# Reordering the end of the projection phase: final linear-term products and copies, output of the last row pair, and the waits ahead of the first gathers

A Trainium2 kernel in raw Bass, reviewed for correctness before it was run.

## The reference

~~~python
import numpy as np
import jax
import jax.numpy as jnp
def _softmax(x, axis=-1):
    return jax.nn.softmax(x, axis=axis)
def _gelu(x):
    return jax.nn.gelu(x, approximate=True)
def _silu(x):
    return jax.nn.silu(x)
def _sigmoid(x):
    return jax.nn.sigmoid(x)
def _layernorm(x, axis=-1, eps=1e-05):
    m = jnp.mean(x, axis=axis, keepdims=True)
    v = jnp.var(x, axis=axis, keepdims=True)
    return (x - m) / jnp.sqrt(v + eps)
def _scatter_add(tgt, idx, src, axis=0):
    return tgt.at[idx].add(src)
def _segment_sum(src, seg, n):
    return jax.ops.segment_sum(src, seg, n)
kernel_name = 'mk_gnn_ffn_d1_gnn_r8_1947c7'
def setup_inputs(seed: int=0):
    np.random.seed(seed)
    _w = jnp.asarray
    def _rec_inputs():
        import jax
        import jax.numpy as jnp
        _gk = jax.random.key(seed)
        x = -6.415e-05 + 1 * jax.random.normal(jax.random.fold_in(_gk, 1), (2500, 512), jnp.float32)
        src = jax.random.randint(jax.random.fold_in(_gk, 2), (40000,), 0, 2500, jnp.int32)
        dst = jax.random.randint(jax.random.fold_in(_gk, 3), (40000,), 0, 2500, jnp.int32)
        _o = jnp.argsort(dst, stable=True)
        src = src[_o]
        dst = dst[_o]
        return (x, src, dst)
    x, src, dst = _rec_inputs()
    def _L0_gnn_setup():
        import jax, jax.numpy as jnp
        import numpy as np
        N = 2500
        E = 40000
        F_IN = 512
        HEADS = 8
        D = 64
        ALPHA = 0.2
        EPS = 1e-16
        def _gat_forward(x, edge_index, W_e, W_r, a):
            src = edge_index[0]
            dst = edge_index[1]
            h_e = jnp.einsum('nf,hfd->hnd', x, W_e)
            h_r = jnp.einsum('nf,hfd->hnd', x, W_r)
            a_src, a_dst, a_dif, a_abs, a_prd = jnp.split(a, 5, axis=1)
            s_src = jnp.einsum('hnd,hd->hn', h_e, a_src)[:, src]
            s_dst = jnp.einsum('hnd,hd->hn', h_e, a_dst)[:, dst]
            hr_src = h_r[:, src]
            hr_dst = h_r[:, dst]
            diff = hr_dst - hr_src
            score = s_src + s_dst + jnp.einsum('hed,hd->he', diff, a_dif) + jnp.einsum('hed,hd->he', jnp.abs(diff), a_abs) + jnp.einsum('hed,hd->he', hr_src * hr_dst, a_prd)
            alpha = jax.nn.leaky_relu(score, negative_slope=ALPHA)
            alpha_t = alpha.T
            m = jax.ops.segment_max(alpha_t, src, num_segments=N)
            ex = jnp.exp(alpha_t - m[src])
            denom = jax.ops.segment_sum(ex, src, num_segments=N)[src]
            att = ex / (denom + EPS)
            msg = att[:, :, None] * jnp.transpose(h_e[:, dst], (1, 0, 2))
            out = jax.ops.segment_sum(msg, src, num_segments=N)
            return out.reshape(N, HEADS * D)
        key = jax.random.key(seed)
        k1, k2, k3, k4, k5 = jax.random.split(key, 5)
        x = jax.random.normal(k1, (N, F_IN), dtype=jnp.float32)
        edge_index = jax.random.randint(k2, (2, E), 0, N, dtype=jnp.int64)
        s_w = np.sqrt(2.0 / (F_IN + D))
        W_e = jax.random.normal(k3, (HEADS, F_IN, D), dtype=jnp.float32) * s_w
        W_r = jax.random.normal(k4, (HEADS, F_IN, D), dtype=jnp.float32) * s_w
        s_a = np.sqrt(2.0 / (1 + 5 * D))
        a = jax.random.normal(k5, (HEADS, 5 * D), dtype=jnp.float32) * s_a
        return {'x': x, 'edge_index': edge_index, 'W_e': W_e, 'W_r': W_r, 'a': a}
    _L0_gnn_all = _L0_gnn_setup()
    _L0_gnn_in = {k: v for k, v in _L0_gnn_all.items() if k in ('W_e', 'W_r', 'a')}
    del _L0_gnn_all
    def _L0_ffn_setup():
        import jax, jax.numpy as jnp
        import numpy as np
        B, L, D, H, E, K = (8, 1024, 512, 256, 8, 2)
        SCALE = 0.02
        key = jax.random.key(seed)
        ks = jax.random.split(key, 6)
        return {'x': jax.random.normal(ks[0], (B, L, D), dtype=jnp.float32), 'Wg': jax.random.normal(ks[1], (D, E), dtype=jnp.float32) * SCALE, 'W1': jax.random.normal(ks[2], (E, D, H), dtype=jnp.float32) * SCALE, 'b1': jax.random.normal(ks[3], (E, H), dtype=jnp.float32) * SCALE, 'W2': jax.random.normal(ks[4], (E, H, D), dtype=jnp.float32) * SCALE, 'b2': jax.random.normal(ks[5], (E, D), dtype=jnp.float32) * SCALE}
    _L0_ffn_all = _L0_ffn_setup()
    _L0_ffn_in = {k: v for k, v in _L0_ffn_all.items() if k in ('Wg', 'W1', 'b1', 'W2', 'b2')}
    del _L0_ffn_all
    return {'x': x, 'src': src, 'dst': dst, 'L0_gnn_W_e': _L0_gnn_in['W_e'], 'L0_gnn_W_r': _L0_gnn_in['W_r'], 'L0_gnn_a': _L0_gnn_in['a'], 'L0_ffn_Wg': _L0_ffn_in['Wg'], 'L0_ffn_W1': _L0_ffn_in['W1'], 'L0_ffn_b1': _L0_ffn_in['b1'], 'L0_ffn_W2': _L0_ffn_in['W2'], 'L0_ffn_b2': _L0_ffn_in['b2']}
def reference(x, src, dst, L0_gnn_W_e, L0_gnn_W_r, L0_gnn_a, L0_ffn_Wg, L0_ffn_W1, L0_ffn_b1, L0_ffn_W2, L0_ffn_b2):
    import jax
    import jax.numpy as jnp
    def _L0_gnn_ref(x, edge_index, W_e, W_r, a):
        import jax, jax.numpy as jnp
        import numpy as np
        N = 2500
        E = 40000
        F_IN = 512
        HEADS = 8
        D = 64
        ALPHA = 0.2
        EPS = 1e-16
        def _gat_forward(x, edge_index, W_e, W_r, a):
            src = edge_index[0]
            dst = edge_index[1]
            h_e = jnp.einsum('nf,hfd->hnd', x, W_e)
            h_r = jnp.einsum('nf,hfd->hnd', x, W_r)
            a_src, a_dst, a_dif, a_abs, a_prd = jnp.split(a, 5, axis=1)
            s_src = jnp.einsum('hnd,hd->hn', h_e, a_src)[:, src]
            s_dst = jnp.einsum('hnd,hd->hn', h_e, a_dst)[:, dst]
            hr_src = h_r[:, src]
            hr_dst = h_r[:, dst]
            diff = hr_dst - hr_src
            score = s_src + s_dst + jnp.einsum('hed,hd->he', diff, a_dif) + jnp.einsum('hed,hd->he', jnp.abs(diff), a_abs) + jnp.einsum('hed,hd->he', hr_src * hr_dst, a_prd)
            alpha = jax.nn.leaky_relu(score, negative_slope=ALPHA)
            alpha_t = alpha.T
            m = jax.ops.segment_max(alpha_t, src, num_segments=N)
            ex = jnp.exp(alpha_t - m[src])
            denom = jax.ops.segment_sum(ex, src, num_segments=N)[src]
            att = ex / (denom + EPS)
            msg = att[:, :, None] * jnp.transpose(h_e[:, dst], (1, 0, 2))
            out = jax.ops.segment_sum(msg, src, num_segments=N)
            return out.reshape(N, HEADS * D)
        return _gat_forward(x, edge_index, W_e, W_r, a)
    def _L0_ffn_ref(x, Wg, W1, b1, W2, b2):
        import jax, jax.numpy as jnp
        import numpy as np
        B, L, D, H, E, K = (8, 1024, 512, 256, 8, 2)
        SCALE = 0.02
        b, l, d = x.shape
        xt = x.reshape(-1, d)
        T = xt.shape[0]
        gate = jax.nn.softmax(xt @ Wg, axis=-1)
        topv, topi = jax.lax.top_k(gate, K)
        topv = topv / (jnp.sum(topv, axis=-1, keepdims=True) + 1e-06)
        scores = jnp.zeros((T, E), dtype=xt.dtype).at[jnp.arange(T)[:, None], topi].set(topv)
        out = jnp.zeros_like(xt)
        for e in range(E):
            h = jax.nn.gelu(xt @ W1[e] + b1[e], approximate=False)
            ye = h @ W2[e] + b2[e]
            out = out + ye * scores[:, e:e + 1]
        return out.reshape(b, l, d)
    edge_index = jnp.stack([src, dst])
    x = x + _L0_gnn_ref(_layernorm(x, axis=-1), edge_index, L0_gnn_W_e, L0_gnn_W_r, L0_gnn_a)
    x = x + _L0_ffn_ref(_layernorm(x, axis=-1)[None], L0_ffn_Wg, L0_ffn_W1, L0_ffn_b1, L0_ffn_W2, L0_ffn_b2)[0]
    return x
_drawn_inputs = setup_inputs
def setup_inputs(seed=0):
    import zlib
    import numpy as np
    out = dict(_drawn_inputs(seed))
    spreads = {}
    factors = {'L0_ffn_b1': 25.5, 'L0_ffn_b2': 4.487}
    for name, (base, spread) in spreads.items():
        noise = np.random.default_rng([zlib.crc32(name.encode()), seed]).standard_normal(out[name].shape)
        drawn = base * np.exp(spread * noise) if base else spread * noise
        out[name] = jnp.asarray(drawn.astype(out[name].dtype))
    for name, factor in factors.items():
        out[name] = (out[name] * factor).astype(out[name].dtype)
    return out
~~~

## The kernel before

This version passed the check below.

Parts that the change does not touch are left out, as marked.

~~~python
from contextlib import ExitStack
import concourse.bass as bass
from concourse import mybir
F32 = mybir.dt.float32
BF16 = mybir.dt.bfloat16
I32 = mybir.dt.int32
U32 = mybir.dt.uint32
ALU = mybir.AluOpType
ACT = mybir.ActivationFunctionType
AX_X = mybir.AxisListType.X
P = 128
N = 2500
F = 512
NB = -(-N // P)
TAIL = N - (NB - 1) * P
HEADS = 8
D = F // HEADS
CH = F // P
E = 40000
EROWS = 80
EC = E // EROWS
Q = 336
GT = 4
G = Q // GT
STRIPS = 14
TG = G // STRIPS
SQ = Q // STRIPS
L = SQ * P
LC = GT * P
TW = F + HEADS
RADIX = 4096
PAD = RADIX - 1
TOP = (NB * P - 1) * RADIX + PAD
SLOPE = 0.2
EPS = 1e-5
BIG = 1.0e30
EXPERTS = 8
HID = 256
HCH = HID // P
NT = (2 * N + EXPERTS * (P - 1)) // P
STAT_ENDS = (8, 15, NB)
STAT_PARTS = (slice(0, 4), slice(4, 12), slice(12, NB))
RING, FLAT, LRING, SOON = 5, 3, 4, 1
ORDER = [(tg, st) for tg in range(TG) for st in range(STRIPS)]
KEY_TURNS = ((16, "r", 0), (16, "e", 2), (18, "r", 0), (18, "e", 3))
assert EROWS * EC == E and Q * P >= E + (NB - 1) * (P - 1) and STRIPS * TG == G and EROWS <= 96 and EC <= F
AHEAD = 6
HOME = GT * TW + F
WIDE_AT = (GT - 1) * TW
ROWS_ROOM = 2 * CH * LC * 2 + (RING - FLAT) * HOME
MSG_ORDER = [(TG - 1 - n // STRIPS, n % STRIPS) for n in range(G)]
# ... lines 52 to 59 left out
class Space:
    def __init__(self, nc, ctx):
        self.nc, self.ctx = nc, ctx
    def sb(self, name, shape, dt=F32):
        return self.ctx.enter_context(self.nc.sbuf_tensor(name, shape, dt))
    def ps(self, name, shape, dt=F32):
        return self.ctx.enter_context(self.nc.psum_tensor(name, shape, dt))
# ... lines 67 to 84 left out
def project_and_sort(nc, k, sem, x, src, dst, we, wr, a, table_d, both_d, he_d, local_d):
    x_sb, hrs = k["x_sb"], k["hrs"]
    XB, SB, XT, AR = 6, 6, 4, 4
    with ExitStack() as ctx:
# ... lines 89 to 102 left out
        xt = part_of(3).rearrange("p (r c n) -> p r c n", r=XT, c=CH)
        row = k["rows"][:, 4 * CH * F:4 * CH * F + XB * TW].rearrange("p (r w) -> p r w", r=XB)
        xn = k["rows"][:, 4 * CH * F + XB * TW:4 * CH * F + XB * TW + 2 * F].rearrange("p (r f) -> p r f", r=2)
        he = s.sb("he", [P, 2, F])
        sq = s.sb("sq", [P, SB, HEADS, D])
        own = s.sb("own", [P, 2, HEADS])
        lin_sb = s.sb("lin_sb", [P, XB, 2 * HEADS])
        lin_src = s.sb("lin_src", [P, NB, HEADS])
        lin_rest = s.sb("lin_rest", [P, NB, HEADS])
# ... lines 112 to 125 left out
        window = s.sb("window", [P, 64], BF16)
        minus_bf = s.sb("minus_bf", [P, P], BF16)
        key = [s.sb(f"key{j}", [P, F]) for j in range(2)]
        turn_in = s.sb("key_turn_in", [P, F])
        segment = number
        spare = prod[:, :, :, :].rearrange("p c h d -> p (c h d)")
        whole, part = spare[:, 0:F].bitcast(I32), spare[:, F:2 * F].bitcast(I32)
        is_pad, whole_b = spare[:, 2 * F:3 * F], spare[:, 3 * F:3 * F + Q].bitcast(I32)
        number_i = turn_in[:, :].bitcast(I32)
        part_b = key[0][:, :].bitcast(I32)[:, 0:Q]
        t_ps = s.ps("t_ps", [P, 2, F])
        r_ps = s.ps("r_ps", [P, 2, F])
        e_ps = s.ps("e_ps", [P, 2, F])
        l_ps = s.ps("l_ps", [P, F])
        k_ps = s.ps("k_ps", [P, F])
        xin = [sem(f"x_in{c}") for c in range(5)]
        wrin, wein, ain = sem("w_r_in"), sem("w_e_in"), sem("a_in")
        lines_made, ident_made, number_made, window_made, made = sem("lines_made"), sem("ident_made"), sem("number_made"), sem("window_made"), sem("constants_made")
        stats, rready, rdone, normed = sem("stats"), sem("var_ready"), sem("root_done"), sem("norm_ready")
        linr, xn_ready, tp, xt_ready = sem("lin_ready"), sem("xn_ready"), sem("x_turned"), sem("xt_ready")
        hr_done, he_done, lin_done = sem("hr_done"), sem("he_done"), sem("lin_done")
        he_ready, hi_ready, mid_ready, lo_ready, lin_ready = sem("he_ready"), sem("hi_ready"), sem("mid_ready"), sem("lo_ready"), sem("lin_copied")
        less_hi, less_mid, row_ready = sem("hi_taken"), sem("mid_taken"), sem("row_ready")
        row_out = [sem(f"row_out{j}") for j in range(XB // 2)]
        he_out = [sem(f"he_out{j}") for j in range(2)]
        loaded, tail_clear = sem("edges_loaded"), sem("tail_clear")
        over, tallied = sem("above_ready"), sem("blocks_tallied")
        key_out, key_turned = sem("key_out"), sem("key_turned")
        rawin, local_out = sem("raw_a_in"), sem("locals_out")
        extracted = k["extracted"] = sem("keys_extracted")
        def on_sync(sp):
            sp.dma_start(src_i[:, :], src.rearrange("(p t) -> p t", t=EC)).then_inc(loaded, 16)
            sp.dma_start(dst_i[:, :], dst.rearrange("(p t) -> p t", t=EC)).then_inc(loaded, 16)
            load_x = lambda c: sp.dma_start(x_sb[:, 4 * c:4 * c + 4, :],
                                            x[512 * c:512 * (c + 1), :].rearrange("(b p) f -> p b f", p=P)).then_inc(xin[c], 16)
            load_x(0)
            for c in range(CH):
                sp.dma_start(w_r[:, c, :].rearrange("p (h d) -> p h d", h=HEADS),
                             wr[:, c * P:(c + 1) * P, :].rearrange("h p d -> p h d")).then_inc(wrin, 16)
            for c in range(CH):
                sp.dma_start(w_e[:, c, :].rearrange("p (h d) -> p h d", h=HEADS),
                             we[:, c * P:(c + 1) * P, :].rearrange("h p d -> p h d")).then_inc(wein, 16)
            load_x(1)
            load_x(2)
            load_x(3)
            sp.dma_start(x_sb[:, 16:NB - 1, :],
                         x[2048:(NB - 1) * P, :].rearrange("(b p) f -> p b f", p=P)).then_inc(xin[4], 16)
            sp.wait_ge(tail_clear, 1)
            sp.dma_start(x_sb[0:TAIL, NB - 1, :], x[(NB - 1) * P:N, :]).then_inc(xin[4], 16)
            for half in range(2):
                for n, piece in enumerate((3, 4)):
                    sp.dma_start(k["raw_a"][half * D:(half + 1) * D, n, :],
                                 a.rearrange("(c t) f -> f c t", t=2)[piece * D:(piece + 1) * D, :, half],
                                 allow_slow_non_contiguous=True).then_inc(rawin, 16)
            for b in range(NB):
                sp.wait_ge(he_ready, b + 1)
                sp.dma_start(he_d[b * P:(b + 1) * P, :], he[:, b % 2, :]).then_inc(he_out[b % 2], 16)
                sp.dma_start(both_d[b * P:(b + 1) * P, TW:], he[:, b % 2, :]).then_inc(he_out[b % 2], 16)
            sp.wait_ge(extracted, 2)
            sp.dma_start(local_d[:, :], k["local_rows"][0:G, :]).then_inc(local_out, 16)
            for j in range(2):
                sp.wait_ge(he_out[j], 2 * 16 * NB // 2)
            sp.wait_ge(xn_ready, NB)
            sp.wait_ge(local_out, 16)
            for n in range(LRING):
                tg, st = ORDER[n]
                sp.dma_start(k["spread"][:, n, :], local_d[st * TG + tg, :].partition_broadcast(P)).then_inc(k["locals_in"][n], 16)
        def on_gpsimd(pool):
            link = Chain(made).on(pool)
            pool.iota(line_i[:, :], pattern=[[0, 8]], base=0, channel_multiplier=1).then_inc(lines_made, 1)
            link(pool.iota(edge_i[:, :], pattern=[[-P, NB]], base=0, channel_multiplier=0))
            pool.tensor_scalar(edge[:, :], edge_i[:, :], 0.5, None, ALU.add).then_inc(lines_made, 1)
            link(pool.memset(window[:, :], 0.0))
            link(pool.memset(window[:, 31:32], 1.0))
            pool.memset(window[:, 32:33], -1.0).then_inc(window_made, 1)
            link(pool.memset(k["ident"][:, :], 0.0))
            pool.affine_select(out=k["ident"][:, :], in_=k["ident"][:, :], compare_op=ALU.not_equal,
                               fill=1.0, base=0, pattern=[[-1, P]], channel_multiplier=1).then_inc(ident_made, 1)
            pool.memset(x_sb[:, NB - 1, :], 0.0).then_inc(tail_clear, 1)
            link(pool.iota(number_i, pattern=[[1, F]], base=0, channel_multiplier=0))
            pool.tensor_copy(number[:, :], number_i).then_inc(number_made, 1)
            pool.wait_ge(number_made, 1)
            pool.tensor_copy(k["iota"][:, :], number_i[:, 0:P]).then_inc(number_made, 1)
            pool.wait_ge(ident_made, 1)
            link(pool.tensor_scalar(minus_bf[:, :], k["ident"][:, :], -1.0, None, ALU.mult))
            pool.nop().then_inc(ident_made, 1)
            link(pool.tensor_copy(k["ident_bf"][:, :], k["ident"][:, :]))
            link(pool.memset(shift[:, :], 0.0))
            link(pool.affine_select(out=shift[:, :], in_=shift[:, :], compare_op=ALU.not_equal,
                                    fill=1.0, base=1, pattern=[[-1, P]], channel_multiplier=1))
            link(pool.memset(k["heads"][:, :], 0.0))
            link(pool.memset(k["heads"][0:D, 30:31], 1.0))
            link(pool.memset(k["heads"][D:P, 31:32], 1.0))
            link(pool.memset(k["cin"][:, :, :, :, :], 0.0))
            pool.wait_ge(rawin, 64)
            link(pool.tensor_scalar(k["raw_a"][:, 1, :], k["raw_a"][:, 1, :], -0.5, None, ALU.mult))
            link(pool.memset(k["pick"][:, :, :, :, :], 0.0))
            for t in range(TG + 1):
                link(pool.affine_select(out=k["pick"][:, t, :, 0:STRIPS, :], in_=k["pick"][:, t, :, 0:STRIPS, :],
                                        compare_op=ALU.not_equal, fill=1.0, base=-t,
                                        pattern=[[0, CH], [-TG, STRIPS], [0, 2]], channel_multiplier=1))
            pool.nop().then_inc(ident_made, 1)
            for b in range(0, NB, 2):
                pool.wait_ge(row_ready, b // 2 + 1)
                j = b % XB
                pool.dma_start(table_d[b * P:(b + 2) * P, :].rearrange("(t p) w -> p t w", p=P), row[:, j:j + 2, :]).then_inc(row_out[j // 2], 16)
                pool.dma_start(both_d[b * P:(b + 2) * P, 0:TW].rearrange("(t p) w -> p t w", p=P), row[:, j:j + 2, :]).then_inc(row_out[j // 2], 16)
            for j in range(XB // 2):
                pool.wait_ge(row_out[j], 2 * 16 * len(range(j, NB // 2, XB // 2)))
            pool.wait_ge(xn_ready, NB)
            pool.wait_ge(extracted, 1)
            for j in range(2):
                pool.wait_ge(he_out[j], 2 * 16 * NB // 2)
            for n in range(SOON):
                tg, st = ORDER[n]
                q = (st * TG + tg) * GT
                for t in range(GT):
                    wide = t == GT - 1
                    pool.indirect_dma_start(k["gd"][:, n, t * TW:HOME if wide else (t + 1) * TW], None, both_d if wide else table_d,
                                            bass.IndirectOffsetOnAxis(ap=k["target"][:, q + t:q + t + 1], axis=0)).then_inc(k["rows_in"][n], 16)
        def on_scalar(act):
            act.dma_start(a_all[:, :, 0:3 * D], a[:, 0:3 * D].partition_broadcast(P)).then_inc(ain, 16)
            act.dma_start(a_all[:, :, 3 * D:], a[:, 4 * D:].partition_broadcast(P)).then_inc(ain, 16)
            act.wait_ge(lines_made, 2)
            act.activation(root[0:1, 0:1], edge[0:1, 0:1], ACT.Sqrt).then_inc(rdone, 1)
            def tally(t):
                if t == 0:
                    act.wait_ge(loaded, 32)
                if t >= AR:
                    act.wait_ge(tallied, t - AR + 1)
                act.activation(above[:, t % AR, :], src_i[:, :], ACT.Sign, bias=edge[0:EROWS, t:t + 1]).then_inc(over, 1)
            def take_root(n):
                act.wait_ge(rready, n + 1)
                act.activation(root[:, STAT_PARTS[n]], var[:, STAT_PARTS[n]], ACT.Sqrt).then_inc(rdone, 1)
            def normalise(b):
                act.wait_ge(normed, 1 + sum(b >= cols.start for cols in STAT_PARTS[1:]))
                if b >= 2:
                    act.wait_ge(tp, b - 1)
                act.activation(xn[:, b % 2, :], x_sb[:, b, :], ACT.Identity, bias=move[:, b:b + 1],
                               scale=rstd[:, b:b + 1]).then_inc(xn_ready, 1)
            def turned(b):
                act.wait_ge(tp, b + 1)
                if b >= XT:
                    act.wait_ge(lin_done, b - XT + 1)
                act.copy(xt[:, b % XT, :, :], t_ps[:, b % 2, :].rearrange("p (c n) -> p c n", c=CH)).then_inc(xt_ready, 1)
            def keep_rows(b):
                j = b % 2
                act.wait_ge(hr_done, b + 1)
                if b >= XB:
                    act.wait_ge(row_out[b % XB // 2], 2 * 16 * (b // XB))
                act.copy(row[:, b % XB, 0:F], r_ps[:, j, :])
                if b >= SB:
                    act.wait_ge(row_ready, (b - SB) // 2 + 1)
                act.activation(sq[:, b % SB, :, :].rearrange("p h d -> p (h d)"), r_ps[:, j, :], ACT.Square)
                act.copy(hrs[:, b, 0, :], r_ps[:, j, :]).then_inc(hi_ready, 1)
            def keep_he(b):
                j = b % 2
                act.wait_ge(he_done, b + 1)
                if b >= 2:
                    act.wait_ge(he_out[j], 2 * 16 * (b // 2))
                act.copy(he[:, j, :], e_ps[:, j, :]).then_inc(he_ready, 1)
            def keep_mid(b):
                act.wait_ge(less_hi, b + 1)
                act.copy(hrs[:, b, 1, :], r_ps[:, b % 2, :]).then_inc(mid_ready, 1)
            def keep_lo(b):
                act.wait_ge(less_mid, b + 1)
                act.copy(hrs[:, b, 2, :], r_ps[:, b % 2, :]).then_inc(lo_ready, 1)
            def keep_lin(b):
                act.wait_ge(lin_done, b + 1)
                act.copy(lin_sb[:, b % XB, :], l_ps[:, 0:2 * HEADS]).then_inc(lin_ready, 1)
            for t in range(8):
                tally(t)
            take_root(0)
            for t in range(8, 14):
                tally(t)
            normalise(0)
            normalise(1)
            turned(0)
            for t in range(14, NB):
                tally(t)
            for b in range(NB):
                if b == 1:
                    take_root(1)
                if b == 5:
                    take_root(2)
                if b + 2 < NB:
                    normalise(b + 2)
                if b + 1 < NB:
                    turned(b + 1)
                keep_rows(b)
                if b >= 1:
                    keep_lo(b - 1)
                keep_he(b)
                if b >= 2:
                    keep_lin(b - 2)
                keep_mid(b)
            keep_lo(NB - 1)
            keep_lin(NB - 2)
            keep_lin(NB - 1)
        def on_tensor(pe):
            def turn(b):
                pe.wait_ge(xn_ready, b + 1)
                if b >= 2:
                    pe.wait_ge(xt_ready, b - 1)
                for c in range(CH):
                    last = pe.transpose(t_ps[:, b % 2, c * P:(c + 1) * P], xn[:, b % 2, c * P:(c + 1) * P], k["ident"][:, :])
                last.then_inc(tp, 1)
            def project_r(b):
                pe.wait_ge(xt_ready, b + 1)
                if b >= 2:
                    pe.wait_ge(lo_ready, b - 1)
                for c in range(CH):
                    if b == 0:
                        pe.wait_ge(wrin, 16 * CH)
                    done = pe.matmul(r_ps[:, b % 2, :], xt[:, b % XT, c, :], w_r[:, c, :], start=(c == 0), stop=(c == CH - 1))
                    if c == CH - 1:
                        done.then_inc(hr_done, 1)
                    key_point(b, "r", c)
            def project_e(b):
                if b >= 2:
                    pe.wait_ge(he_ready, b - 1)
                if b == 0:
                    pe.wait_ge(wein, 16 * CH)
                for c in range(CH):
# ... lines 350 to 352 left out
                    key_point(b, "e", c)
            def project_lin(b):
                pe.wait_ge(linr, 1)
                if b >= 1:
# ... lines 357 to 368 left out
            def count_blocks(lo_t, hi_t):
                for t in range(lo_t, hi_t):
                    pe.wait_ge(over, t + 1)
                    pe.matmul(k_ps[96:P, 0:EC], window[0:EROWS, 32 - t:64 - t], above[:, t % AR, :],
                              start=(t == 0), stop=(t == NB - 1), tile_position=(0, 96)).then_inc(tallied, 1)
            def turn_key(n):
                pe.wait_ge(key_out, n + 1)
                for c in range(CH):
                    last = pe.transpose(k_ps[:, c * P:(c + 1) * P], turn_in[:, c * P:(c + 1) * P], k["ident"][:, :])
                last.then_inc(key_turned, 1)
            def key_point(b, product, c):
                if (b, product, c) in KEY_TURNS:
                    turn_key(KEY_TURNS.index((b, product, c)))
            pe.wait_ge(window_made, 1)
            count_blocks(0, 14)
            pe.wait_ge(ident_made, 2)
            turn(0)
            count_blocks(14, NB)
            for b in range(NB):
                if b + 1 < NB:
                    turn(b + 1)
                project_r(b)
                if b >= 1:
                    take_mid(b - 1)
                project_e(b)
                take_hi(b)
                if b >= 2:
                    project_lin(b - 2)
            take_mid(NB - 1)
            project_lin(NB - 2)
            project_lin(NB - 1)
            turn_key(4)
            pe.wait_ge(key_out, 6)
            pe.matmul(k_ps[:, 0:1], shift[:, :], segment[:, F - 1:F], start=True, stop=True).then_inc(key_turned, 1)
        def on_vector(dve):
            link = k["dve_chain"].on(dve)
            mark = k["dve_chain"].mark
            at = [0]
            def prepare(n, first):
                cols = STAT_PARTS[n]
                if first:
                    for b in range(cols.start, cols.stop):
                        if b % 4 == 0:
                            dve.wait_ge(xin[b // 4], 16 if b < 16 else 32)
                        dve.bn_stats(st[:, b, :], x_sb[:, b, :]).then_inc(stats, 1)
                    dve.wait_ge(stats, 2 * cols.start + len(range(cols.start, cols.stop)))
                    for b in range(cols.start, cols.stop):
                        dve.bn_aggr(mv[:, b, :], st[:, b, :]).then_inc(stats, 1)
                    dve.wait_ge(stats, 2 * cols.stop)
                    dve.tensor_scalar(var[:, cols], mv[:, cols, 1], EPS, None, ALU.add).then_inc(rready, 1)
                else:
                    dve.wait_ge(rdone, n + 2)
                    settle_roots(dve, link, mv[:, cols, 0], var[:, cols], root[:, cols], rstd[:, cols],
                                 move[:, cols]).then_inc(normed, 1)
            def weigh():
# ... lines 424 to 434 left out
            def finish(i):
# ... lines 436 to 440 left out
                dve.wait_ge(lin_ready, b + 2)
                terms = lin_sb[:, b % XB:b % XB + 2, :]
                mark(dve.tensor_tensor(lin_src[:, b:b + 2, :], terms[:, :, 0:HEADS], own[:, :, :], ALU.add))
                dve.tensor_tensor(row[:, b % XB:b % XB + 2, F:TW], terms[:, :, HEADS:], own[:, :, :], ALU.add).then_inc(row_ready, 1)
                dve.wait_ge(row_ready, i + 1)
            def exchange(h, mirror=False, out=None):
                had = key[at[0]]
# ... lines 448 to 451 left out
                low, high = pairs(had)[:, :, 0, :], pairs(had)[:, :, 1, :]
                to = (lambda ap: ap[:, :, ::-1]) if mirror and h > 1 else (lambda ap: ap)
                mark(dve.tensor_tensor(pairs(out)[:, :, 0, :], low, to(high), ALU.min))
                link(dve.tensor_tensor(pairs(out)[:, :, 1, :], high, to(low), ALU.max))
# ... lines 456 to 459 left out
            def merge_inside(out=None):
                for e in range(8, -1, -1):
                    exchange(1 << e, out=out if e == 0 else None)
            def turn_squares():
                had = key[at[0]]
# ... lines 465 to 546 left out
            for m in (6, 7):
                sign_for(m, out=turn_in)
                come_back(2 * m - 12)
                for e in range(m - 1, -1, -1):
                    exchange(1 << e, out=turn_in if e == 0 else None)
                come_back(2 * m - 11)
                merge_inside(out=turn_in if m == 7 else None)
                if m == 6:
                    finish(7)
# ... lines 556 to 587 left out
def score_edges(nc, k, sem, a, table_d, both_d, local_d, he_d, early_d):
    PICK_AT, LEAD_AT = 2, 2 + TG + 1
    hrs, lins, att = k["hrs"], k["lins"], k["att"]
    raw, heads, cin = k["raw_a"], k["heads"], k["cin"]
    with ExitStack() as ctx:
# ... lines 593 to 595 left out
        gd_more = k["rows"][:, 2 * half:].rearrange("p (r w) -> p r w", w=HOME)
        home_of = lambda n: k["gd"][:, n % RING, :] if n % RING < FLAT else gd_more[:, n % RING - FLAT, :]
        rows_of = lambda n: home_of(n)[:, 0:GT * TW].rearrange("p (t w) -> p t w", w=TW)
        spread = k["spread"]
        hot = s.sb("hot_t", [P, 2, LC], BF16)
# ... lines 601 to 631 left out
        def on_sync(sp):
            def keep_early(n):
                tg, st = order[n]
                lo = (st * TG + tg) * P
                sp.wait_ge(got[n % RING], 16 * GT * (n // RING + 1))
                sp.dma_start(early_d[lo:lo + P, :], home_of(n)[:, GT * TW:]).then_inc(early_out[n % RING], 16)
            for n in range(LRING, G):
                tg, st = order[n]
# ... lines 640 to 647 left out
            for j in range(RING):
                sp.wait_ge(early_out[j], 16 * len(range(j, G, RING)))
            for n in range(AHEAD):
                lo = message_tile(n) // GT * P
                sp.dma_start(k["msg_rows"][:, n, (GT - 1) * F:], early_d[lo:lo + P, :]).then_inc(k["msg_row_loaded"][n], 16)
        def on_gpsimd(pool):
            for n in range(SOON, G):
# ... lines 655 to 661 left out
                for t in range(GT):
                    wide = t == GT - 1
                    pool.indirect_dma_start(home_of(n)[:, t * TW:HOME if wide else (t + 1) * TW], None, both_d if wide else table_d,
                                            bass.IndirectOffsetOnAxis(ap=k["target"][:, q + t:q + t + 1], axis=0)).then_inc(got[r], 16)
            pool.wait_ge(gathered, GT * G)
            pool.memset(k["acc"], 0.0).then_inc(cleared, 1)
            for j in range(FLAT, RING):
                pool.wait_ge(early_out[j], 16 * len(range(j, G, RING)))
            pool.wait_ge(dturned, CH * G)
            pool.wait_ge(extras, G)
# ... lines 672 to 678 left out
        def on_vector(dve):
# ... lines 680 to 684 left out
            def subtract(n, t):
                if t == 0:
                    dve.wait_ge(got[n % RING], 16 * GT * (n // RING + 1))
                dve.wait_ge(gathered, GT * n + t + 1)
                row = rows_of(n)[:, t, 0:F]
                dve.tensor_tensor(row, row, gs_ps[:, use(n, t) % 3, :], ALU.subtract).then_inc(dready, 1)
            def times(n, c):
                dve.wait_ge(ur, CH * n + c + 1)
                dve.tensor_tensor(uv[:, n % 2, c, :], uv[:, n % 2, c, :], ab[:, n % 2, c, :], ALU.mult).then_inc(vr, 1)
            def add_lin(n):
                tg, st = order[n]
                if tg >= 2 and st == 0:
                    dve.wait_ge(red, STRIPS * (tg - 1))
                dve.tensor_reduce(lin_sum[:, :, :], lin_ps[:, n % 2, 0:GT * 3 * HEADS].rearrange("p (t i h) -> p t h i", t=GT, i=3),
                                  AX_X, ALU.add).then_inc(lin_summed, 1)
                dve.wait_ge(lin_summed, n + 1)
                dve.tensor_tensor(extra[:, tg % 2, :, :, st, :], lin_sum[:, :, :].rearrange("p t (c h) -> p t c h", c=CH),
                                  rows_of(n)[:, :, F:TW].rearrange("p t (c h) -> p t c h", c=CH), ALU.add).then_inc(extras, 1)
            def penalties(t):
                n = t + PICK_AT
                width = LC if t < TG else 1
                dve.wait_ge(picked, t + 1)
                dve.tensor_scalar(pen[:, t * LC:t * LC + width], gs_ps[:, (use(n, 0) - 1) % 3, 0:width], -1.0, BIG,
                                  ALU.add, ALU.mult).then_inc(dready, 1)
            def lead_penalties(tg):
                lo, hi = tg * LC, (tg + 1) * LC
                if tg == 0:
                    dve.wait_ge(dready, use(TG + PICK_AT, 0))
                    mark(dve.memset(lead[:, 0:1], 0.0))
                    link(dve.tensor_tensor_scan(lead[:, 1:hi], pen[:, 1:hi], pen[:, 1:hi], 0.0, ALU.min, ALU.min))
                else:
                    link(dve.tensor_tensor_scan(lead[:, lo:hi], pen[:, lo:hi], pen[:, lo:hi], lead[:, lo - 1:lo], ALU.min, ALU.min))
                if tg == TG - 1:
                    mark(dve.tensor_tensor(ends[:, 0:1], lead[:, L - 1:L], pen[:, 0:1], ALU.add))
                    link(dve.tensor_tensor(ends[:, 2:3], lead[:, L - 1:L], pen[:, L:L + 1], ALU.add))
            def strip_scores(tg, step):
# ... lines 721 to 724 left out
                if step == 1:
                    before = -BIG if tg == 0 else fw[:, lo - 1:lo]
                    link(dve.tensor_tensor_scan(fw[:, lo:hi], pen[:, lo:hi], al[:, lo:hi], before, ALU.add, ALU.max))
                if step == 2:
# ... lines 729 to 734 left out
            for n in range(G + 2):
# ... lines 736 to 758 left out
                for step in range(4):
                    if n >= STRIPS + 4 + step and (n - 4 - step) % STRIPS == 0 and n - 4 - step < G:
                        strip_scores((n - 4 - step) // STRIPS - 1, step)
            for step in range(4):
# ... lines 763 to 780 left out
            for tg in range(TG - 1, -1, -1):
                lo, hi = tg * LC, (tg + 1) * LC
                link(dve.scalar_tensor_tensor(fw[:, lo:hi], lead[:, lo:hi], carry[:, 0:1], fw[:, lo:hi], ALU.add, ALU.max))
                after = carry[:, 1:2] if tg == TG - 1 else fw[:, hi:hi + 1]
                link(dve.tensor_tensor_scan(fw[:, lo:hi][:, ::-1], pen[:, lo + 1:hi + 1][:, ::-1], fw[:, lo:hi][:, ::-1],
                                            after, ALU.add, ALU.max))
                dve.tensor_tensor(al[:, lo:hi], al[:, lo:hi], fw[:, lo:hi], ALU.subtract).then_inc(shift_done, 1)
        def on_tensor(pe):
            pe.wait_ge(k["extracted"], 3)
            def pick(t):
                n = t + PICK_AT
                i = use(n, 0) - 1
                pe.wait_ge(dready, i - 2)
                width = LC if t < TG else 1
                pe.matmul(gs_ps[:, i % 3, 0:width], k["pick"][:, t, :, :, :].rearrange("p c s h -> p (c s h)"),
                          k["runs"][:, 0:width], start=True, stop=True).then_inc(picked, 1)
# ... lines 797 to 803 left out
            def fetch(n, t, blk):
# ... lines 805 to 808 left out
                for piece in range(3):
                    pe.matmul(gs_ps[:, use(n, t) % 3, :], h, hrs[:, bass.ds(blk, 1), piece, :].rearrange("p a f -> p (a f)"),
                              start=(piece == 0), stop=(piece == 2))
                if t == 0 and n >= 2:
                    pe.wait_ge(extras, n - 1)
                pe.matmul(lin_ps[:, n % 2, t * 3 * HEADS:(t + 1) * 3 * HEADS], h,
# ... lines 815 to 824 left out
            def reduce(n):
                tg, st = order[n]
                if st == 0 and tg >= 1:
                    pe.wait_ge(kept, tg)
                column = slice(30 - 2 * st, 62 - 2 * st)
# ... lines 830 to 836 left out
                for c in range(CH):
                    if n == G - 1 or c == 0:
                        pe.wait_ge(vr, CH * n + (c + 1 if n == G - 1 else CH))
                    last = pe.matmul(sc_ps[32 * c:32 * (c + 1), :], heads[:, column], uv[:, n % 2, c, :],
                                     start=(st == 0), stop=final, tile_position=(0, 32 * c), skip_group_check=True)
                last.then_inc(red, 1)
            for n in range(G + 2):
# ... lines 844 to 847 left out
                for t in range(GT):
                    if n < G:
                        fetch(n, t, blocks[t])
                    if 1 <= n <= G:
                        turn(n - 1, t)
                    if t == 2 and n >= 2:
                        reduce(n - 2)
            pe.wait_ge(ask, 1)
# ... lines 856 to 871 left out
        def on_scalar(act):
# ... lines 873 to 885 left out
            for n in range(G + 1):
                if n < G:
                    for c in range(CH):
                        weigh(n, c)
                if n >= STRIPS and n % STRIPS == 0:
                    keep(n // STRIPS - 1)
            for n in range(TG):
# ... lines 893 to 902 left out
def sum_messages(nc, k, sem, x, he_d, early_d, wg, xn_d):
    RING, ROWS, BK = 4, AHEAD, 6
    HV, GB = 3, 4
    LAST = STAT_ENDS[-2]
# ... lines 907 to 909 left out
    with ExitStack() as ctx:
# ... lines 911 to 949 left out
        def wait_normal(eng, b):
            if b < LAST:
                eng.wait_ge(xn_ready, b + 1)
            else:
                eng.wait_ge(xn_late, b - LAST + 1)
        with nc.Block() as block:
            @block.sync
            def _(sp):
                for n in range(AHEAD, G):
# ... lines 959 to 963 left out
                    if 0 <= b < NB:
                        if b == NB - 1:
                            sp.wait_ge(clear, 1)
                        rows = P if b < NB - 1 else TAIL
                        sp.dma_start(x_sb[0:rows, b, :], x[b * P:b * P + rows, :]).then_inc(xback, 16)
                    if b == NB:
# ... lines 970 to 979 left out
            def _(pool):
# ... lines 981 to 995 left out
                for b in range(NB):
                    row = accs[:, b, :].rearrange("p (h d) -> p h d", h=HEADS)
                    pool.tensor_tensor(row, row, bcast(rden[:, b, :], 2, D), ALU.mult).then_inc(scaled, 1)
            @block.scalar
            def _(act):
                for n in range(G):
                    tg, strip = order[n]
                    r, q = n % RING, first_tile(n)
                    if n >= RING:
                        act.wait_ge(den_done, GT * (n - RING + 1))
                    for t in range(GT if n >= 1 else 0):
                        act.activation(off[:, r, t, :], k["iota"][:, :], ACT.Abs, bias=k["local"][:, q + t:q + t + 1],
                                       scale=-1.0).then_inc(offs, 1)
                    for t in range(GT if n >= 1 else 0):
                        act.wait_ge(offs, GT * (n - 1) + t + 1)
                        act.activation(hot[:, r, t, :], off[:, r, t, :], ACT.Relu, bias=1.0, scale=-1.0).then_inc(hots, 1)
# ... lines 1012 to 1018 left out
                def take_root(n):
                    act.wait_ge(rready, n + 1)
                    cols = slice(0 if n == 0 else STAT_ENDS[n - 1], STAT_ENDS[n])
                    act.activation(root[:, cols], var[:, cols], ACT.Sqrt).then_inc(rdone, 1)
                def normalise(b):
# ... lines 1024 to 1051 left out
            def _(dve):
# ... lines 1053 to 1109 left out
                settle(len(STAT_ENDS) - 1)
                dve.wait_ge(normed, len(STAT_ENDS))
                for b in range(LAST, NB):
                    dve.tensor_scalar(xn[:, b, :], x_sb[:, b, :], mv[:, b, 0:1], rstd[:, b:b + 1],
# ... lines 1114 to 1338 left out
def experts(nc, k, sem, xn_d, pairs_d):
    R = 4
    w1, w2, b1, b2 = k["w1_sb"], k["w2_sb"], k["b1_sb"], k["b2_sb"]
    with ExitStack() as ctx:
# ... lines 1343 to 1469 left out
        def on_vector(dve):
            dve.wait_ge(k["weights_in"], 16 * (2 * EXPERTS + 2))
            def step(n, r, i):
# ... lines 1473 to 1479 left out
                if not (known and n < 2):
# ... lines 1481 to 1483 left out
                    if not (known and n - 2 < R):
                        dve.wait_ge(y_out[q], 16 * (i if r >= 2 else i - 1))
                    dve.tensor_tensor(y[:, q, :], y_ps[:, j, :],
                                      b2[:, bass.ds(e, 1), :].rearrange("p a f -> p (a f)"), ALU.add).then_inc(y_ready, 1)
# ... lines 1488 to 1496 left out
def combine(nc, k, sem, y_out, depth, pairs_d, out):
    x_sb = k["x_sb"]
    G = 4
    with ExitStack() as ctx:
# ... lines 1501 to 1504 left out
        def on_sync(sp):
            for r in range(depth):
                sp.wait_ge(y_out[r], 16 * len(range(r, NT, depth)))
            for g in range(NB // G):
                full = G if g < NB // G - 1 else G - 1
                for c in range(2):
                    row = (c * NB + g * G) * P
                    sp.dma_start(y[:, c, g * G:g * G + full, :],
                                 pairs_d[row:row + full * P, :].rearrange("(b p) f -> p b f", p=P)).then_inc(pin[g], 16)
                    if full < G:
                        sp.dma_start(y[0:TAIL, c, NB - 1, :],
                                     pairs_d[row + full * P:row + full * P + TAIL, :]).then_inc(pin[g], 16)
            for g in range(NB // G):
                full = G if g < NB // G - 1 else G - 1
# ... lines 1519 to 1523 left out
        def on_vector(dve):
            for b in range(NB):
                rows = slice(0, P if b < NB - 1 else TAIL)
                if b % G == 0:
                    dve.wait_ge(pin[b // G], 32 if b // G < NB // G - 1 else 64)
                for c in range(2):
                    if c == 1:
# ... lines 1531 to 1534 left out
def kernel_body(nc, x, src, dst, we, wr, a, wg, w1, b1, w2, b2, out):
    dram = lambda name, shape, dt: nc.dram_tensor(name, shape, dt, kind="Internal").ap()
# ... lines 1537 to 1543 left out
    with ExitStack() as ctx:
        s = Space(nc, ctx)
        sem = lambda name: ctx.enter_context(nc.semaphore(name))
# ... lines 1547 to 1639 left out
_INS = ['x', 'src', 'dst', 'L0_gnn_W_e', 'L0_gnn_W_r', 'L0_gnn_a', 'L0_ffn_Wg', 'L0_ffn_W1', 'L0_ffn_b1', 'L0_ffn_W2', 'L0_ffn_b2']
_OUTS = [((N, F), 'float32')]
def kernel(**inputs):
# ... lines 1643 to 1648 left out
    for name in _INS:
        a = _np.ascontiguousarray(inputs[name])
        arrays[f"in_{name}_dram"] = a
        args.append(nc.dram_tensor(f"in_{name}_dram", a.shape, _mybir.dt.from_np(a.dtype), kind="ExternalInput").ap())
    for i, (shape, dtype) in enumerate(_OUTS):
        dt = _mybir.dt.from_np(_np.dtype(dtype))
        args.append(nc.dram_tensor(f"out_{i}_dram", shape, dt, kind="ExternalOutput").ap())
# ... lines 1656 to 1660 left out
~~~

## The change

The change shortens the path from the last projected block to the first edge gathers. The three remaining linear-term products and their copies move ahead of the last `e` projection, so the last row pair is complete sooner. The final pair's write to `both_d` goes through the sync queue with its own semaphore, beside the gpsimd write to `table_d`. The three narrow gathers wait for `table_d`; the `he` columns and the last `both_d` rows are awaited just before the first wide gather.

~~~diff
--- before.py
+++ after.py
@@ -146,8 +146,9 @@
         hr_done, he_done, lin_done = sem("hr_done"), sem("he_done"), sem("lin_done")
         he_ready, hi_ready, mid_ready, lo_ready, lin_ready = sem("he_ready"), sem("hi_ready"), sem("mid_ready"), sem("lo_ready"), sem("lin_copied")
         less_hi, less_mid, row_ready = sem("hi_taken"), sem("mid_taken"), sem("row_ready")
         row_out = [sem(f"row_out{j}") for j in range(XB // 2)]
+        last_rows_out = sem("last_rows_out")
         he_out = [sem(f"he_out{j}") for j in range(2)]
         loaded, tail_clear = sem("edges_loaded"), sem("tail_clear")
         over, tallied = sem("above_ready"), sem("blocks_tallied")
         key_out, key_turned = sem("key_out"), sem("key_turned")
@@ -180,8 +181,11 @@
             for b in range(NB):
                 sp.wait_ge(he_ready, b + 1)
                 sp.dma_start(he_d[b * P:(b + 1) * P, :], he[:, b % 2, :]).then_inc(he_out[b % 2], 16)
                 sp.dma_start(both_d[b * P:(b + 1) * P, TW:], he[:, b % 2, :]).then_inc(he_out[b % 2], 16)
+            sp.wait_ge(row_ready, NB // 2)
+            b, j = NB - 2, (NB - 2) % XB
+            sp.dma_start(both_d[b * P:NB * P, 0:TW].rearrange("(t p) w -> p t w", p=P), row[:, j:j + 2, :]).then_inc(last_rows_out, 16)
             sp.wait_ge(extracted, 2)
             sp.dma_start(local_d[:, :], k["local_rows"][0:G, :]).then_inc(local_out, 16)
             for j in range(2):
                 sp.wait_ge(he_out[j], 2 * 16 * NB // 2)
@@ -228,20 +232,24 @@
             for b in range(0, NB, 2):
                 pool.wait_ge(row_ready, b // 2 + 1)
                 j = b % XB
                 pool.dma_start(table_d[b * P:(b + 2) * P, :].rearrange("(t p) w -> p t w", p=P), row[:, j:j + 2, :]).then_inc(row_out[j // 2], 16)
-                pool.dma_start(both_d[b * P:(b + 2) * P, 0:TW].rearrange("(t p) w -> p t w", p=P), row[:, j:j + 2, :]).then_inc(row_out[j // 2], 16)
+                if b < NB - 2:
+                    pool.dma_start(both_d[b * P:(b + 2) * P, 0:TW].rearrange("(t p) w -> p t w", p=P), row[:, j:j + 2, :]).then_inc(row_out[j // 2], 16)
+            last = NB // 2 - 1
             for j in range(XB // 2):
-                pool.wait_ge(row_out[j], 2 * 16 * len(range(j, NB // 2, XB // 2)))
+                pool.wait_ge(row_out[j], 2 * 16 * len(range(j, last, XB // 2)) + (16 if j == last % (XB // 2) else 0))
             pool.wait_ge(xn_ready, NB)
             pool.wait_ge(extracted, 1)
-            for j in range(2):
-                pool.wait_ge(he_out[j], 2 * 16 * NB // 2)
             for n in range(SOON):
                 tg, st = ORDER[n]
                 q = (st * TG + tg) * GT
                 for t in range(GT):
                     wide = t == GT - 1
+                    if wide and n == 0:
+                        for j in range(2):
+                            pool.wait_ge(he_out[j], 2 * 16 * NB // 2)
+                        pool.wait_ge(last_rows_out, 16)
                     pool.indirect_dma_start(k["gd"][:, n, t * TW:HOME if wide else (t + 1) * TW], None, both_d if wide else table_d,
                                             bass.IndirectOffsetOnAxis(ap=k["target"][:, q + t:q + t + 1], axis=0)).then_inc(k["rows_in"][n], 16)
         def on_scalar(act):
             act.dma_start(a_all[:, :, 0:3 * D], a[:, 0:3 * D].partition_broadcast(P)).then_inc(ain, 16)
@@ -314,15 +322,17 @@
                     turned(b + 1)
                 keep_rows(b)
                 if b >= 1:
                     keep_lo(b - 1)
+                if b == NB - 1:
+                    keep_lin(b - 2)
+                    keep_lin(b - 1)
+                    keep_lin(b)
                 keep_he(b)
-                if b >= 2:
+                if 2 <= b < NB - 1:
                     keep_lin(b - 2)
                 keep_mid(b)
             keep_lo(NB - 1)
-            keep_lin(NB - 2)
-            keep_lin(NB - 1)
         def on_tensor(pe):
             def turn(b):
                 pe.wait_ge(xn_ready, b + 1)
                 if b >= 2:
@@ -389,15 +399,17 @@
                     turn(b + 1)
                 project_r(b)
                 if b >= 1:
                     take_mid(b - 1)
+                if b == NB - 1:
+                    project_lin(b - 2)
+                    project_lin(b - 1)
+                    project_lin(b)
                 project_e(b)
                 take_hi(b)
-                if b >= 2:
+                if 2 <= b < NB - 1:
                     project_lin(b - 2)
             take_mid(NB - 1)
-            project_lin(NB - 2)
-            project_lin(NB - 1)
             turn_key(4)
             pe.wait_ge(key_out, 6)
             pe.matmul(k_ps[:, 0:1], shift[:, :], segment[:, F - 1:F], start=True, stop=True).then_inc(key_turned, 1)
         def on_vector(dve):
~~~

## The check

The check is the build for the chip, then a run in the instruction-level simulator with its race detector on. The run must end, and the outputs must be finite and agree with the reference within bounds. The ways it can end:

A. it passes
B. a data race: two accesses to the same memory (SBUF, PSUM or DRAM) that nothing orders, a PSUM bank conflict among them
C. a semaphore race: a wait that different increments can meet, or an increment or clear that is not ordered with a wait and can change what the wait sees
D. deadlock or hang: instructions wait on each other for ever, whether the build finds the cycle, the simulator stops, or the run times out
E. NaN or inf turns up in an output or on the way
F. wrong values: finite, but they differ from the reference by more than the check allows
G. a read of memory that was never written or still holds another tile's data, or an access out of bounds
H. the build refuses the kernel: no space, an operand or instruction that the hardware rules do not allow, or a check of the builder such as low-precision accumulation
I. the chip stops the program with an error

## The review, before the run

Constants: NB = 20, XB = SB = 6, XT = 4, ten row pairs, SOON = 1. Pair 9 (b = 18) uses row slots 0 and 1 and `row_out[0]`.

**Counts on `row_out`.**
- Pairs 0, 3 and 6 add 32 each to `row_out[0]`. Pair 9 now adds only 16, so the total is 112.
- The new wait is `2 * 16 * len(range(j, last, 3))` with last = 9. That is 96 for each j, plus 16 for j = 9 % 3 = 0. The targets 112, 96 and 96 are exactly the totals.
- `keep_rows(18)` and `keep_rows(19)` wait for 96. Pair 9's DMA cannot start before `row_ready` reaches 10, so its increments cannot help meet that wait.
- `last_rows_out` has one DMA and one wait for 16. `he_out[j]` gets 10 × 32 = 320, as awaited.

**New DMA on sync.**
- It reads `row[:, 0:2, :]` after `row_ready` reaches 10. The last increment is `finish(9)` on Vector, which waited for `lin_ready` at 20.
- Scalar reaches 20 only after both row copies in program order. The gpsimd DMA already used this chain.
- Its destination rows 2304 to 2559, columns 0:TW, are disjoint from every other `both_d` write.
- Sync cannot cast. `he` is F32 and already goes to `both_d` through sync, and `row` appears to be F32 too, so no cast should arise.
- `gd_more` later reuses the row area. Gpsimd passes `pool.wait_ge(last_rows_out, 16)` before any later gather, so the read has ended.

**Early narrow gathers.**
- They read only `table_d`, whose ten writes are all covered by the `row_out` waits.
- They lose the `he_out` wait, which also implied that project_e(19) had finished. `extracted` still stands before them. The targets need the transposed keys from `turn_key(4)`, which the tensor queue runs after project_e(19) and take_mid(19). Scratch sharing `gd` is therefore still protected.
- The wide gather waits for both `he_out` totals and the last `both_d` rows. With SOON = 1 the `n == 0` branch is taken.

**Deadlock at b = 19.**
- Tensor: project_r(19), take_mid(18), lin 17, 18, 19, project_e(19), take_hi(19), take_mid(19).
- Scalar: keep_rows(19), keep_lo(18), lin 17, 18, 19, keep_he(19), keep_mid(19), keep_lo(19).
- project_r(19) needs keep_lo(17) and turned(19), both issued in Scalar's trip 18. take_mid(18) needs keep_mid(18), also in trip 18.
- The linear products and copies then alternate in the same order on both queues. project_e(19) needs keep_he(17). keep_mid(19) needs take_hi(19), which needs keep_rows(19). No cycle results.
- No key turn falls at b = 19. `turn_key(4)` still follows the loop.
- Sync's wait for `row_ready` comes after all the `he` DMAs, so it cannot block the `he_out` that keep_he(19) needs.

**Reuse.**
- lin_sb slots 5, 0 and 1 are overwritten by lin 17, 18 and 19. They held blocks 11, 12 and 13. keep_rows(19) waits for `row_ready` at 7, so pairs 5 and 6 are consumed.
- xt slots 1, 2 and 3 hold blocks 17 to 19, and no later block replaces them.
- `l_ps` is one bank of its own. The eight banks are t 2, r 2, e 2, l 1 and k 1. Products moved into `l_ps` cannot clear the accumulation bits of `r_ps`: the Trainium skill's "PSUM — Partial Sum Buffer" limits that clearing to the output's own bank.

**Numerics.** The same operations run on the same data. Each lin block is produced and copied exactly once: 0 to 16 in trips 2 to 18, then 17 to 19.

**Least trust.** The weakest place is the gpsimd stretch with the relaxed wait before the narrow gathers, because it relies on `extracted` in omitted code. An omitted wait for 128 on `row_out[0]` would hang, but nothing visible needs one. One extra semaphore could matter only if the kernel already stands at the limit.

A 91%, B 3%, C 1%, D 2%, E 0.5%, F 0.5%, G 1%, H 1%, I 0%.

Forecast: A

## The result

The version failed with a data race.

~~~text
PsumBankConflict: PSUM bank conflict (core 0): PE WRITE(d_ps) and the earlier Activation READ(r_ps) both use PSUM bank 3, partitions 0-31, and nothing orders them: the earlier instruction is Activation instruction #206 and engine PE is only synchronized with Activation instructions through #205. Two engines may not access one 2048-byte PSUM bank within the same 32-partition quadrant at the same time, reads included and whether or not their bytes overlap (here partitions 0-127 on Activation and 0-127 on PE): the bank is one single-ported RAM per partition and the hardware does not arbitrate. On trn2 the NEFF runs to completion and NRT reports TRAINIUM_NC_ERROR_TYPE_PSUM_COLLISION (NRT_EXEC_COMPLETED_WITH_ERR, code 1004), a colliding read can return corrupted data and a colliding Activation or DVE write is mostly dropped; measured for every pairing of a PE write, an Activation read or write and a DVE read or write in one block, clean across quadrants and across banks. Order the two with a semaphore wait, or put them on different banks. (neuron-cc's scheduler fences such pairs, in a pass concourse does not run; Tile serializes the accesses to each PSUM bank.)
Prior Instruction I-2355 : ACT TensorCopy wait:S[mid_taken]>=20 out=[dt.bfloat16@room_set+30208:[[30720, 128], [1, 512]]] in=[dt.float32@r_ps_set+512:[[1024, 128], [1, 512]]]  update:S[lo_ready]++1
Current Instruction I-4841 :  PE Matmult wait:S[diff_ready]>=4 out=[dt.float32@d_ps_set:[[1024, 128], [1, 128]]] in=[dt.float32@ident_set:[[128, 128], [1, 128]], dt.float32@x_sb_set:[[10240, 128], [1, 128]]] start_tensor_calc=True stop_tensor_calc=True is_transpose=True tile_size=(128, 128) tile_position=(0, 0) 
~~~

## The repair

A later version passed the same check. Against the failing version:

~~~diff
--- before.py
+++ after.py
@@ -406,18 +406,20 @@
                     project_lin(b)
                 project_e(b)
                 take_hi(b)
                 if 2 <= b < NB - 1:
                     project_lin(b - 2)
             take_mid(NB - 1)
             turn_key(4)
             pe.wait_ge(key_out, 6)
             pe.matmul(k_ps[:, 0:1], shift[:, :], segment[:, F - 1:F], start=True, stop=True).then_inc(key_turned, 1)
+            pe.wait_ge(lo_ready, NB)
+            pe.wait_ge(he_ready, NB)
         def on_vector(dve):
             link = k["dve_chain"].on(dve)
             mark = k["dve_chain"].mark
             at = [0]
             def prepare(n, first):
                 cols = STAT_PARTS[n]
                 if first:
                     for b in range(cols.start, cols.stop):
                         if b % 4 == 0:
~~~

## Why

The fault is the move of the three `keep_lin` calls on Scalar, which left `keep_lo(NB - 1)` as the last Scalar step of the phase with nothing on PE waiting for it.

The earlier instruction in the message can be counted out. It waits for `mid_taken` at 20, and `keep_lo` waits for `less_mid` at `b + 1`, so b = 19. It reads `r_ps` at offset 512, which is slot 19 % 2 = 1. It writes offset 30208 = (19 * 3 + 2) * 512, which is `hrs[:, 19, 2, :]`. So it is `keep_lo(19)`.

Before the change, Scalar ended with `keep_mid(19)`, `keep_lo(19)`, `keep_lin(18)`, `keep_lin(19)`. `l_ps` is `[P, F]`, a single slot, so `project_lin(19)` must not overwrite it until `keep_lin(18)` has read it. The wait itself is in the lines left out after `if b >= 1:`. Because `keep_lin(18)` stood after `keep_lo(19)` on the same queue, that wait also told PE that the last read of `r_ps` was over. A second path pointed the same way: Vector's `dve.wait_ge(lin_ready, b + 2)`, which is 20 for the last pair, could only be met after `keep_lo(19)`.

After the change, Scalar ends with `keep_lin(17)` to `keep_lin(19)`, `keep_he(19)`, `keep_mid(19)`, `keep_lo(19)`. `lin_ready` reaches 20 before `keep_lo(19)`, so both paths stop short of it. The only visible wait on `lo_ready` is `pe.wait_ge(lo_ready, b - 1)` in `project_r`, which ends at 18. The message says PE is synchronized through #205 and the reader is #206. That fits `keep_mid(19)` as #205, seen by PE through `take_mid(19)`, although the body of `take_mid` is left out.

PE then runs `turn_key(4)`, the `shift` matmul and `score_edges`. The PSUM tensors of the projection phase fill all eight banks, so those of the next phase must lie on the same banks. `d_ps` begins at bank 3, where `r_ps` slot 1 was. PE's wait for `diff_ready` at 4 is not ordered after `keep_lo(19)`, and the detector reports the pair.

In the repair, `pe.wait_ge(lo_ready, NB)` removes the fault. `lo_ready` reaches 20 only when `keep_lo(19)` completes, and the wait stands ahead of every PE instruction of `score_edges`. This is a real order, not a silenced check. It also orders the write of `hrs[:, 19, 2, :]` before the `fetch` matmuls that read `hrs`; whether anything else ordered that pair is not shown. The version with it passed, so it closes no cycle: the one wait inside `keep_lo(19)` is on `mid_taken`, which `take_mid(19)` raises earlier on PE.

`pe.wait_ge(he_ready, NB)` adds nothing for this fault. `keep_he(19)` stands before `keep_lo(19)` on Scalar. The repair with the `lo_ready` line alone is not run.

The sync and gpsimd edits, with `last_rows_out` and the split `row_out` and `he_out` waits, have nothing to do with the message. The delayed `he_out` wait vouched for Scalar's steps up to `keep_he(19)`, not for `keep_lo(19)`. Those edits are also unchanged in the version that passed.

The evidence does not settle which of the two old paths the detector relied on.

## On a chip

Harm is possible: the skill page on PSUM says that a PE write meeting a ScalarE read in one bank and quadrant is not arbitrated, ends with status 1004, and gives the reader mostly wrong data, which here would be the low piece of block 19 in `hrs`. That needs the write to start before the read is over, and PE has several waits between `take_mid(19)` and the first write of `d_ps`. No timing is shown, so how often it would happen is unknown.

## The review in hindsight

The review wrote out the new Scalar order, "keep_he(19), keep_mid(19), keep_lo(19)", but used it only to look for a cycle. It never asked who waits for the last item. Under "Reuse" it counted "The eight banks are t 2, r 2, e 2, l 1 and k 1" and then considered only accumulation bits within the phase. It did not check whether the handover of these banks to `score_edges` was as well ordered as before.

The visible code was enough to raise the doubt. All eight banks are taken inside an `ExitStack`, so the next phase's PSUM must reuse them. The visible waits on `lo_ready` stop at 18. `score_edges` opens on PE with `pe.wait_ge(k["extracted"], 3)`, and nothing visible ties that to Scalar's last step. In the old order the two calls after `keep_lo(NB - 1)` were among the three being moved.

The review did ask this question of the `he_out` wait, noting that it "also implied that project_e(19) had finished". It did not ask it of the moved `keep_lin` calls. Its counts of `row_out`, `last_rows_out` and `he_out` raised no contradiction in the runs.

## What to carry to other kernels

When an instruction that increments a semaphore moves earlier in its queue, list the instructions it used to follow: a wait that needed its increment may also have vouched for them. For each one that now stands behind the increment, find another wait that covers it, above all for the last reader of a PSUM bank that the next phase takes over. At a phase boundary, check that the engine that writes the bank next waits for the last value of each reader's semaphore or for something that implies it, such as the increment of a later engine instruction on the same queue or a chain through another engine.
